# A change to a kernel

A Trainium2 kernel in raw Bass. Each change is traced through the code before it is run; then its result is given, and at the end why.

## The inputs

From the reference program:

~~~python
kernel_name = 'mk_adaln_d2_jaxref_r4_bd8e20'
~~~

The reference program's inputs, by name, type and shape:

~~~text
L0_attn_x: float32 [4, 1024, 256]
L0_attn_Wq: float32 [256, 256]
L0_attn_bq: float32 [256]
L0_attn_Wk: float32 [256, 256]
L0_attn_bk: float32 [256]
L0_attn_Wv: float32 [256, 256]
L0_attn_bv: float32 [256]
L0_attn_Wbeta: float32 [16, 256]
L0_attn_bbeta: float32 [16]
L0_attn_Wo: float32 [256, 256]
L0_attn_bo: float32 [256]
L0_attn_wq_conv: float32 [256, 4]
L0_attn_bq_conv: float32 [256]
L0_attn_wk_conv: float32 [256, 4]
L0_attn_bk_conv: float32 [256]
L0_attn_wv_conv: float32 [256, 4]
L0_attn_bv_conv: float32 [256]
L0_attn_norm_w: float32 [16]
L0_ffn_router_w: float32 [256, 16]
L0_ffn_wg_r: float32 [16, 256, 64]
L0_ffn_wu_r: float32 [16, 256, 64]
L0_ffn_wd_r: float32 [16, 64, 256]
L0_ffn_wg_s: float32 [2, 256, 128]
L0_ffn_wu_s: float32 [2, 256, 128]
L0_ffn_wd_s: float32 [2, 128, 256]
L0_c: float32 [4, 256]
L0_wmod: float32 [256, 1536]
L1_attn_W_in: float32 [256, 256]
L1_attn_b_in: float32 [256]
L1_attn_W_qkva: float32 [2048, 256]
L1_attn_b_qkva: float32 [2048]
L1_attn_W_y: float32 [256, 512]
L1_attn_b_y: float32 [256]
L1_attn_W_out: float32 [256, 256]
L1_attn_b_out: float32 [256]
L1_attn_h0_re: float32 [8, 32, 32]
L1_attn_h0_im: float32 [8, 32, 32]
L1_ffn_uzman_embeddings: float32 [8, 256]
L1_ffn_W1: float32 [8, 256, 1024]
L1_ffn_b1: float32 [8, 1024]
L1_ffn_W2: float32 [8, 1024, 256]
L1_ffn_b2: float32 [8, 256]
L1_ffn_onbellek_durumu: float32 [8]
L1_c: float32 [4, 256]
L1_wmod: float32 [256, 1536]
~~~

## The kernel

This version passes the check below. Parts that the changes do not touch are left out, as marked.

~~~python
import itertools
from contextlib import ExitStack
import numpy as np
import concourse.bass as bass
from concourse import mybir
F32 = mybir.dt.float32
I32 = mybir.dt.int32
U32 = mybir.dt.uint32
ALU = mybir.AluOpType
ACT = mybir.ActivationFunctionType
AX = mybir.AxisListType
P = 128
# ... lines 13 to 15 left out
NSEG = L // SEG
# ... lines 17 to 46 left out
CH = 32
# ... lines 48 to 55 left out
    at = 0
# ... lines 57 to 64 left out
    at = 0
# ... lines 66 to 73 left out
class Signal:
    def __init__(self, handle, rest, nxt, pre):
        self.handle, self.rest, self.nxt, self.pre, self.count = handle, rest, nxt, pre, 0
    def base(self, seg):
        return self.rest * max(seg, 0) + self.nxt * min(max(seg + 1, 0), NSEG) + self.pre * min(max(seg - PRE, 0), NSEG)
def build(nc, ins, out):
    with ExitStack() as ctx:
# ... lines 81 to 98 left out
        before = sb("before", [P, P])
# ... lines 100 to 158 left out
        PX, _ = carve(13312, [P, KC, B, PAST + SEG])
# ... lines 160 to 163 left out
        EXP, _ = carve(0, [P, 4, KC, B, SEG])
        Q_next, _ = carve(0, [P, KC, B, SEG])
        XX, _ = carve(4096, [P, 2, NCH, H0, HD0])
        WT, _ = carve(6144, [P, KC, NCH, SEG])
# ... lines 168 to 173 left out
        Nsub, _ = carve(14000, [P, 2, CH, CH])
        sub_prod, _ = carve(16048, [P, 2, CH * CH])
        Usub, _ = carve(20480, [P, 2, CH, CH])
# ... lines 177 to 197 left out
        def level_table(hg, lev):
            n = NT >> lev
            if lev == LEVELS:
                return totals[:, hg]
            return TTs[hg] if lev == 0 else wides[hg][:, :, NT - 2 * n:NT - n]
        K2s = (K2a, xn[:, :, :].rearrange("p b d -> p (b d)").rearrange("p (r b t) -> p r b t", r=2, b=B))
        t1, o = carve(o, [P, 2, NT])
        t2, o = carve(o, [P, 2, NT])
        raws = [TTb[:, i] for i in range(HG)]
        u1, u2 = [hT[:, k].rearrange("p b t -> p (b t)").rearrange("p (r t) -> p r t", r=2) for k in range(KC)]
        score, o = carve(o, [P, HP, B, 2, SEG])
        scores = ([score[:, h] for h in range(HP)],
                  [ring[:, i, :].rearrange("p (b r t) -> p b r t", b=B, r=2) for i in (0, 1, 3, 4)])
        score_pairs = ([score[:, 2 * i:2 * i + 2] for i in range(2)],
                       [ring[:, 3 * i:3 * i + 2, :].rearrange("p h (b r t) -> p h b r t", b=B, r=2) for i in range(2)])
        nears = [v.rearrange("p (h b r t) -> p h b r t", h=HP, b=B, r=2)
                 for v in (h_tok[:, :, :].rearrange("p b d -> p (b d)"), y2_flat[:, 2 * NT:4 * NT])]
        first_raws = [score[:, :, :, :, SEG - BLK + i * BLK // 2:SEG - BLK + (i + 1) * BLK // 2] for i in range(HG)]
        Hx, o = carve(o, [P, B, 2, HP, 2 * HD1])
        KTs = [k2[:, :, :, :].rearrange("p r b t -> p (r b t)").rearrange("p (b r c) -> p b r c", b=B, r=2) for k2 in K2s]
        sqh, _ = carve(12288, [P, KC, B, SEG])
        rt, o = carve(19480, [P, 16, B, E1])
        rs, o = carve(o, [P, 24, B])
        o = 0
        w1, o = carve(o, [P, 2, 2, SLOT])
        w2, o = carve(o, [P, 2, 2, SLOT])
        b1, o = carve(o, [P, 2, HT1])
        b2, o = carve(o, [P, 2, D])
        h_rows, o = carve(o, [P, 2, 2, D])
        h_cols, o = carve(o, [P, 2, KC, T1])
        hid1, o = carve(o, [P, 2, HT1, T1])
        y_rows, o = carve(o, [P, 2, 2, D])
        plan, o = carve(o, [P, 8, TILES1 * E1])
        zeros, o = carve(o, [P, 2, D])
        x_of, o = carve(o, [P, 3, B, D])
        o = 0
        y_of, o = carve(o, [P, 3, 2, B, D])
        mixed, o = carve(o, [P, 3, B, D])
        banks_ = ctx.enter_context(nc.psum_tensor("banks", [P, 8, 512], F32))
        bank = [banks_[:, i, :] for i in range(8)]
        signals = []
        def signal(name, rest=0, nxt=0, pre=0):
            s = Signal(ctx.enter_context(nc.semaphore(name)), rest, nxt, pre)
            signals.append(s)
            return s
        tables_in = signal("tables_in")
        silu_done = signal("silu_done")
        mod_cols = signal("mod_cols")
        mod_rows = signal("mod_rows")
        mod_rows_taken = signal("mod_rows_taken")
        emb_sq = signal("emb_sq")
        emb_sum = signal("emb_sum")
        emb_root = signal("emb_root")
        started = signal("started")
        seg_open = signal("seg_open")
        x_in = signal("x_in", rest=16)
        x_next_in = signal("x_next_in", pre=16)
        x_out = signal("x_out", rest=16)
        ring_in = [signal(f"ring_in{i}", rest=16 * len(range(i, EXPERT_AT, SLOTS))) for i in range(SLOTS)]
        h_out = signal("h_out", rest=16 * 2 * B)
        n_out = signal("n_out", nxt=16)
        n_in = signal("n_in", nxt=32)
        u_out = signal("u_out", nxt=16)
        u_in = signal("u_in", nxt=64)
        dve_step = signal("dve_step", rest=222, nxt=13, pre=36)
        pre_var = signal("pre_var", pre=1)
        pre_rows = signal("pre_rows", pre=1)
        rank_read = signal("rank_read", rest=1)
        ln_var_ok = signal("ln_var_ok", rest=3)
        xn_ok = signal("xn_ok", rest=3)
        px_free = signal("px_free", pre=6)
        conv_ok = signal("conv_ok", pre=3)
        kp_ok = signal("kp_ok", pre=2)
        na_ok = signal("na_ok", nxt=16)
# ... lines 272 to 277 stand in the diff
        on_ok = signal("on_ok", nxt=2)
        logit_sub = signal("logit_sub", rest=1)
        comb_ok = signal("comb_ok", rest=1)
        comb_copied = signal("comb_copied", rest=1)
        hid0_ok = signal("hid0_ok", rest=10)
        res_taken = signal("res_taken")
        x_done = signal("x_done", rest=6)
        mag_ok = signal("mag_ok", rest=2)
        k_neg = signal("k_neg")
        v3_ok = signal("v3_ok", rest=4)
        a_ok = signal("a_ok", rest=16)
        q_ready = signal("q_ready", rest=16)
        q_neg = signal("q_neg", rest=2)
        masked = signal("masked", rest=10)
        block_ok = signal("block_ok", rest=10)
        state_ok = signal("state_ok", rest=2)
        hsq_ok = signal("hsq_ok", rest=1)
        rt_var = signal("rt_var", rest=1)
        rt_gap = signal("rt_gap", rest=1)
        hot_ok = signal("hot_ok", rest=1)
        pos_ok = signal("pos_ok", rest=1)
        h_tok_ok = signal("h_tok_ok", rest=2)
        ln_tr = signal("ln_tr", rest=3)
        pre_tr = signal("pre_tr", pre=2)
        proj = signal("proj", pre=6)
        k_tok_mm = signal("k_tok_mm", pre=2)
        v_tok_mm = signal("v_tok_mm", pre=2)
        beta_mm = signal("beta_mm", pre=1)
        nrm = signal("nrm", pre=2)
        kpT_mm = signal("kpT_mm", pre=2)
        gram_mm = signal("gram_mm", nxt=2)
        tx_mm = signal("tx_mm", nxt=1)
        wt_mm = signal("wt_mm", nxt=2)
        ws_mm = signal("ws_mm", nxt=8)
        su_mm = signal("su_mm", nxt=8)
        az_mm = signal("az_mm", nxt=1)
        ot_mm = signal("ot_mm", nxt=2)
        res = signal("res", rest=6)
        router = signal("router", rest=2)
        comb_tr = signal("comb_tr", rest=1)
        gate_mm = signal("gate_mm", rest=10)
        up_mm = signal("up_mm", rest=10)
        down0_used = signal("down0_used", rest=2)
        u_mm = signal("u_mm", rest=2)
        plane_mm = signal("plane_mm", rest=12)
        v_mm = signal("v_mm", rest=4)
        scored = signal("scored", rest=16)
        y_mm = signal("y_mm", rest=4)
        kt_mm = signal("kt_mm", rest=8)
        r_mm = signal("r_mm", rest=2)
        y3_mm = signal("y3_mm", rest=2)
        h_tok_mm = signal("h_tok_mm", rest=2)
        rank_mm = signal("rank_mm", rest=1)
        act_step = signal("act_step")
        pre_root = signal("pre_root", pre=1)
        pre_hT = signal("pre_hT", pre=1)
        k_root = signal("k_root", pre=1)
        q_root = signal("q_root", pre=1)
        ln_root = signal("ln_root", rest=3)
        hT_ok = signal("hT_ok", rest=3)
        px_ok = signal("px_ok", pre=6)
        beta_ok = signal("beta_ok", pre=1)
        sq_ok = signal("sq_ok", pre=4)
        par_ok = signal("par_ok", pre=4)
        k_tok_ok = signal("k_tok_ok", pre=2)
        v_tok_ok = signal("v_tok_ok", pre=2)
        kpT_ok = signal("kpT_ok", pre=2)
        root = signal("root", nxt=1)
        xx_ok = signal("xx_ok", nxt=4)
        wt_ok = signal("wt_ok", nxt=2)
        o_sq = signal("o_sq", nxt=2)
        ot_ok = signal("ot_ok", nxt=2)
        exp_ok = signal("exp_ok", rest=1)
        sg_ok = signal("sg_ok", rest=10)
        u_ok = signal("u_ok", rest=2)
        plane_ok = signal("plane_ok", rest=12)
        mag_root = signal("mag_root", rest=2)
        hx_ok = signal("hx_ok", rest=16)
        laid = signal("laid", rest=4)
        laid_middle = signal("laid_middle", rest=2)
        y2_ok = signal("y2_ok", rest=4)
        kt_ok = signal("kt_ok", rest=8)
        y3_ok = signal("y3_ok", rest=2)
        rt_root = signal("rt_root", rest=1)
        rt_exp = signal("rt_exp", rest=1)
        zeroed = signal("zeroed", rest=6)
        k_ready = signal("k_ready", rest=14)
        numbered = signal("numbered")
        plan_ok = signal("plan_ok")
        spots_ok = signal("spots_ok")
        zero_out = signal("zero_out")
        w1_in = [signal(f"w1_in{i}") for i in range(2)]
        w2_in = [signal(f"w2_in{i}") for i in range(2)]
        rows_in = [signal(f"rows_in{i}") for i in range(2)]
        y_out = [signal(f"y_out{i}") for i in range(2)]
        turned = signal("turned")
        cols_ok = signal("cols_ok")
        h1_mm = signal("h1_mm")
        hid1_ok = signal("hid1_ok")
        down_mm = signal("down_mm")
        y_ok = signal("y_ok")
        y_back = [signal(f"y_back{i}") for i in range(3)]
        x_back = [signal(f"x_back{i}") for i in range(3)]
        mixed_ok = signal("mixed_ok")
        mixed_out = [signal(f"mixed_out{i}") for i in range(3)]
        last = {}
        def up(s, who=None):
            s.count += 1
            if who is not None:
                last[who] = s
            return s.handle, 1
        def up16(s):
            s.count += 16
            return s.handle, 16
        def counted(seg, mine):
            for s in mine:
                assert s.count == s.base(seg + 1)
        def turns(turn):
            for seg in range(PRE, NSEG):
                turn(seg, seg >= 0, -1 <= seg < NSEG - 1, seg + 2 < NSEG)
        n_d = nc.dram_tensor("n_d", (NCH, CH, H0 * B, CH), F32, kind="Internal").ap()
        u_d = nc.dram_tensor("u_d", (2, H0 * B, 2, CH, CH), F32, kind="Internal").ap()
        h_d = nc.dram_tensor("h_d", (E1 * REGION + T1, D), F32, kind="Internal").ap()
        y_d = nc.dram_tensor("y_d", (TILES1 * T1, D), F32, kind="Internal").ap()
        x_d = nc.dram_tensor("x_d", (NSEG, P, B, D), F32, kind="Internal").ap()
        x_seg = ins["x"].rearrange("b (s p) d -> s p b d", p=SEG)
        out_seg = out.rearrange("b (s p) d -> s p b d", p=SEG)
        block = ctx.enter_context(nc.Block())
        TABLES = [(w_qkv, "w_qkv"), (w_beta, "w_beta"), (w_o, "w_o"), (w_router, "w_router"), (w_in, "w_in"),
                  (w_out, "w_out"), (w_emb, "w_emb"),
                  (cols, "cols"), (c_cols, "c_cols")]
        wmod = [arena[:, 12288 + i * KC * 1536:12288 + (i + 1) * KC * 1536].rearrange("p (k n) -> p k n", k=KC)
                for i in range(2)]
        masks = arena[:, 9216:9216 + LEVELS * 64]
        apart = arena[:, 4608:4608 + P].bitcast(I32)
        counting = arena[:, 5120:5120 + TILES1].bitcast(I32)
        @block.sync
        def _(sp):
            for t, name in TABLES:
                sp.dma_start(t[:], ins[name]).then_inc(tables_in.handle, 16)
            sp.dma_start(rows[:, :], ins["rows"].partition_broadcast(P)).then_inc(tables_in.handle, 16)
            m0, m1 = CONSTS["masks"][0], CONSTS["sel"][0]
            sp.dma_start(consts[:, 0:m0], ins["consts"][:, 0:m0]).then_inc(tables_in.handle, 16)
            sp.dma_start(consts[:, m0:], ins["consts"][:, m1:]).then_inc(tables_in.handle, 16)
            sp.dma_start(masks, ins["consts"][:, m0:m1]).then_inc(tables_in.handle, 16)
            for i in range(2):
                sp.dma_start(wmod[i], ins["wmod"][i]).then_inc(tables_in.handle, 16)
            for g in range(HG):
                for b in range(B):
                    sp.dma_start(H3[:, g, b, 1:3], ins["h0"][:, g]).then_inc(tables_in.handle, 16)
            def turn(seg, rest, nxt, pre):
                def at(s, k):
                    return s.handle, s.base(seg) + k
                if seg == PRE:
                    sp.wait_ge(started.handle, 4)
                    sp.sem_inc(seg_open.handle, 1)
                def load_next():
                    sp.dma_start(X_next, x_seg[seg + 2:seg + 3].rearrange("a p b d -> (a p) b d")).then_inc(*up16(x_next_in))
                if pre and not rest:
                    if nxt:
                        sp.wait_ge(pre_tr.handle, pre_tr.base(seg - 1) + KC)
                    load_next()
                def load(n):
                    if n >= SLOTS:
                        was = n - SLOTS
                        if was < DOWN0_AT:
                            free = at(up_mm, 2 * was + 2)
                        elif was < V_AT:
                            d = was - DOWN0_AT
                            free = at(down0_used, d + 1) if d + 1 < len(DOWN0) else at(res, 4)
                        elif was < QKA_AT:
                            free = at(v_mm, B)
                        elif was < Y_AT:
                            free = at(plane_mm, 4 * (was - QKA_AT + 1))
                        else:
                            free = at(y3_mm, KC)
                        sp.wait_ge(*free)
                    sp.dma_start(ring[:, n % SLOTS, :], ins["w_ring"][n]).then_inc(*up16(ring_in[n % SLOTS]))
                if rest:
                    here = x_seg[seg:seg + 1]
                    sp.wait_ge(x_out.handle, x_out.base(seg))
                    if seg > 0:
                        sp.wait_ge(xn_ok.handle, xn_ok.base(seg - 1) + 3)
                    sp.dma_start(X[:, :, :], here.rearrange("a p b d -> (a p) b d")).then_inc(*up16(x_in))
                    for n in range(SLOTS):
                        load(n)
                if nxt:
                    sp.wait_ge(*at(na_ok, 16))
                    sp.dma_start(n_d.rearrange("c s g t -> (c s) (g t)"),
                                 NA[:, 0].rearrange("p h b t -> p (h b t)")).then_inc(*up16(n_out))
                    sp.wait_ge(*at(n_out, 16))
                    for half in range(2):
                        src = n_d[2 * half:2 * half + 2].rearrange("c s g t -> g (c s) t")
                        sp.dma_start(Nsub[64 * half:64 * half + 64].rearrange("p c s t -> p (c s) t"), src)\
# ... lines 472 to 475 left out
                if nxt:
                    sp.wait_ge(*at(sub_ok, 1))
                    sp.dma_start(u_d.rearrange("a g c s t -> (a g) (c s t)"),
                                 Usub.rearrange("p c s t -> p (c s t)")).then_inc(*up16(u_out))
# ... lines 480 to 550 left out
        def _(act):
# ... lines 552 to 559 left out
            act.sem_inc(started.handle, 1)
            def turn(seg, rest, nxt, pre):
                def at(s, k):
                    return s.handle, s.base(seg) + k
                def settle():
                    s = last[me]
                    act.wait_ge(s.handle, s.count)
# ... lines 567 to 840 left out
                act.sem_inc(started.handle, 1)
# ... lines 842 to 853 left out
        def _(dve):
# ... lines 855 to 863 left out
            once(dve.memset(Usub, 0.0))
            once(dve.memset(Usub.rearrange("p c s t -> p c (s t)")[:, :, 0:CH * CH:CH + 1], 1.0))
# ... lines 866 to 873 left out
            dve.tensor_tensor(c_wide, c_wide, silu_c[:, :, :, :].rearrange("p a k b -> p (a k b)").unsqueeze(2)
                              .to_broadcast([P, 2 * KC * B, P]), ALU.mult).then_inc(emb_sq.handle, 1)
# ... lines 876 to 884 left out
            dve.sem_inc(mod_cols.handle, 1)
# ... lines 886 to 892 left out
                once(dve.scalar_tensor_tensor(g, half_t, -1.0, g, ALU.add, ALU.mult))
            for n in range(NCH):
                blk = slice(BLK * n, BLK * n + BLK)
                once(dve.tensor_copy(near_masks[blk, 0:BLK], ident[blk, blk]))
                once(dve.tensor_copy(near_masks[blk, BLK:].rearrange("p (l j) -> p l j", l=INNER),
                                     masks.rearrange("p (l j) -> p l j", l=LEVELS)
                                     [blk, 0:INNER, BLK // 2 * n:BLK // 2 * n + BLK // 2]))
            dve.wait_ge(numbered.handle, 2)
            once(dve.tensor_scalar(before[:, :], apart, 0.0, None, ALU.is_gt))
            once(dve.tensor_copy(tile_no[:, :], counting))
            once(dve.tensor_scalar(region[:, :], tile_no[:, 0:E1], float(REGION), None, ALU.mult))
            once(dve.tensor_scalar(step16[:, :], tile_no[:, 0:16], float(T1), None, ALU.mult))
            dve.wait_ge(numbered.handle, 2 + NCH)
            once(dve.tensor_scalar(causal[:, 0], near[:, :], 0.0, -1.0, ALU.is_lt, ALU.mult))
            once(dve.tensor_scalar(causal[:, 1], near[:, :], 0.0, None, ALU.is_ge))
            for e in range(2):
                once(dve.tensor_reduce(parity[:, e:e + 1], const("ones16")[:, HD0 * e:P:2 * HD0], AX.X, ALU.add))
            once(dve.tensor_copy(bb_wide[:, :], col("bbeta")[0:H0].to_broadcast([H0, P])))
            for k in range(KC):
                once(dve.tensor_scalar(w_o[:, k], w_o[:, k], col("norm_w"), None, ALU.mult))
            once(dve.tensor_copy(next_row[:, :], region[:, :]))
            dve.sem_inc(started.handle, 1)
            def turn(seg, rest, nxt, pre):
                def at(s, k):
                    return s.handle, s.base(seg) + k
                def settle():
                    s = last[me]
                    dve.wait_ge(s.handle, s.count)
                def step(ins_):
                    ins_.then_inc(*up(dve_step, me))
                    settle()
                def norm_sums(rows_, ready):
                    if me in last:
                        settle()
                    for b in range(B):
                        ins_ = dve.bn_stats(ln_stats[:, b, :], rows_[:, b, :])
                    step(ins_)
                    for b in range(B):
                        ins_ = dve.bn_aggr(ln_mv[:, b, :], ln_stats[:, b, :])
                    step(ins_)
                    dve.tensor_scalar(ln_var[:, :], ln_mv[:, :, 1], 1e-5, None, ALU.add).then_inc(*up(ready, me))
                def norm_rows(rows_, out_, done):
                    step(dve.reciprocal(ln_rstd[:, :], ln_std[:, :]))
                    for b in range(B):
                        ins_ = dve.tensor_scalar(out_[:, b, :], rows_[:, b, :], ln_mv[:, b, 0:1], ln_rstd[:, b:b + 1],
                                                 ALU.subtract, ALU.mult)
                    ins_.then_inc(*up(done, me))
                def layer_norm(n):
                    norm_sums(X, ln_var_ok)
                    dve.wait_ge(*at(ln_root, n + 1))
                    norm_rows(X, xn, xn_ok)
                def next_norm():
                    dve.wait_ge(*at(x_next_in, 16))
                    norm_sums(X_next, pre_var)
                    dve.wait_ge(*at(pre_root, 1))
                    norm_rows(X_next, X_next, pre_rows)
                def residual(n, banks, blk, which, bias):
                    for j in range(2):
                        two = slice(2 * j, 2 * j + 2)
                        dve.wait_ge(*at(res, 2 * n + j + 1))
                        y = bank[banks[j]][:, :].rearrange("p (b d) -> p b d", b=2)
                        g = gates[:, blk, which, two]
                        if bias is None:
                            step(dve.tensor_tensor(xn[:, two], y, g, ALU.mult))
                        else:
                            step(dve.tensor_tensor(xn[:, two], y, row(bias).unsqueeze(1).to_broadcast([P, 2, D]),
                                                   ALU.add))
                            step(dve.tensor_tensor(xn[:, two], xn[:, two], g, ALU.mult))
                        dve.tensor_tensor(X[:, two], X[:, two], xn[:, two], ALU.add).then_inc(*up(x_done, me))
                if seg == PRE:
                    dve.wait_ge(seg_open.handle, 1)
                def flat4(v):
                    return v.rearrange("p k b h -> p (k b h)")
                def substitute(first, end):
# ... lines 967 to 973 stand in the diff
                    q = slice(CH * c, CH * c + CH)
                    for k in range(KC):
                        dve.wait_ge(*at(ws_mm, KC * c + k + 1))
                        dve.tensor_tensor(Zc[q, k].rearrange("p j (h e) -> p j h e", e=HD0),
                                          XX[q, 0, :, k * HC:(k + 1) * HC],
                                          bank[6 + k][q, :].rearrange("p (j h e) -> p j h e", j=NCH, e=HD0), ALU.subtract)\
                           .then_inc(*up(z_ok, me))
                def chunk_state(c):
                    for k in range(KC):
                        dve.wait_ge(*at(su_mm, KC * c + k + 1))
                        step(dve.tensor_tensor(S_add[:, k], bank[6 + k][:, :].rearrange("p (b j) -> p b j", b=B),
                                               const("ones16").unsqueeze(1).to_broadcast([P, B, P]), ALU.mult))
                        dve.tensor_tensor(S0[:, k], S0[:, k], S_add[:, k], ALU.add).then_inc(*up(s_ok, me))
                def conv(i, first, end):
                    z = CONV_ORDER[i]
                    y = (Kc, Q_next, Vc)[z]
                    if first == 0:
                        for k in range(KC):
                            ins_ = dve.tensor_copy(PX[:, k, :, 0:PAST], past[:, z * KC + k])
                        step(ins_)
                    else:
                        settle()
                    for tap in range(first, end):
                        out_ = Qc if z == 1 and tap == TAPS - 1 else y
                        for k in range(KC):
                            n = z * KC + k
                            if tap == 0:
                                dve.wait_ge(*at(px_ok, i * KC + k + 1))
                                ins_ = dve.tensor_scalar(y[:, k], PX[:, k, :, 0:SEG], col("w_conv", 4 * n),
                                                         col("bqkv_conv", n), ALU.mult, ALU.add)
                            else:
                                dve.wait_ge(dve_step.handle, dve_step.count - 1)
                                ins_ = dve.scalar_tensor_tensor(out_[:, k], PX[:, k, :, tap:tap + SEG],
                                                                col("w_conv", 4 * n + tap), y[:, k], ALU.mult, ALU.add)
                            ins_.then_inc(*up(dve_step, me))
                    if end == TAPS:
                        settle()
                        for k in range(KC):
                            dve.tensor_copy(past[:, z * KC + k], PX[:, k, :, SEG:]).then_inc(*up(px_free, me))
                        dve.sem_inc(*up(conv_ok))
                def scaled_keys():
                    dve.wait_ge(*at(k_root, 1))
                    rk = flat4(norms[:, 0])
                    step(dve.tensor_scalar(rk, rk, 1e-6, None, ALU.add))
                    step(dve.reciprocal(rk, rk))
                    dve.wait_ge(*at(beta_ok, 1))
                    step(dve.tensor_tensor(flat4(beta_n[:, :, :, :]), rk, rk, ALU.mult))
                    step(dve.tensor_tensor(flat4(beta_n[:, :, :, :]), flat4(beta_n[:, :, :, :]), flat4(beta_t[:, :, :, :]),
                                           ALU.mult))
                    dve.wait_ge(*at(k_tok_ok, 2))
                    for k in range(KC):
                        dve.tensor_tensor(Kp[:, k].rearrange("p b (h d) -> p b h d", d=HD0),
                                          VK[:, 1, :, k * P:(k + 1) * P].rearrange("p b (h d) -> p b h d", d=HD0),
                                          beta_n[:, k].unsqueeze(3).to_broadcast([P, B, HC, HD0]), ALU.mult)\
                           .then_inc(*up(kp_ok, me))
                def query_norms():
                    dve.wait_ge(*at(q_root, 1))
                    rq = flat4(norms[:, 1])
                    step(dve.tensor_scalar(rq, flat4(q_norm[:, :, :, :]), 1e-6, None, ALU.add))
                    step(dve.reciprocal(rq, rq))
                def masked_gram(k):
                    for g in range(4):
                        dve.wait_ge(*at(gram_mm, k + 1))
                        for x in range(2):
                            dve.tensor_tensor(NA[:, x, k * HC + 2 * g:k * HC + 2 * g + 2],
                                              bank[GRAM_BANKS[k][g]][:, :]
                                              .rearrange("p (b x e t) -> p x e b t", b=B, x=2, e=2)[:, x],
                                              causal[:, x].unsqueeze(1).unsqueeze(1).to_broadcast([P, 2, B, CH]), ALU.mult)\
                               .then_inc(*up(na_ok, me))
                def delta_out():
                    dve.wait_ge(*at(o_sq, KC))
                    rq = flat4(norms[:, 1])
                    total, var, root_, f = [flat4(o_sum[:, i]) for i in range(4)]
                    step(dve.tensor_reduce(total, Osq.rearrange("p k b h e -> p (k b h) e"), AX.X, ALU.add))
# ... lines 1048 to 1053 left out
                    for k in range(KC):
                        dve.tensor_tensor(On[:, k].rearrange("p b h e -> p (b h) e"),
                                          bank[4 + k][:, :].rearrange("p (g e) -> p g e", e=HD0),
                                          o_sum[:, 3, k].rearrange("p b h -> p (b h)").unsqueeze(2)
                                          .to_broadcast([P, B * HC, HD0]), ALU.mult).then_inc(*up(on_ok, me))
# ... lines 1059 to 1069 left out
                if rest:
                    def wide(v, n):
                        return v.unsqueeze(2).to_broadcast([P, B, n])
                    def pick(best, hot, scores, tie, rev, s1, s2, m):
# ... lines 1074 to 1081 left out
                        step(dve.tensor_tensor(s2, s1, rev.unsqueeze(1).to_broadcast([P, B, n]), ALU.mult))
# ... lines 1083 to 1128 left out
                    if nxt:
                        substitute(SUB_STEPS[-1], CH)
                        dve.sem_inc(*up(sub_ok))
                    flat = "p r b t -> p r (b t)"
                    def twice(v):
                        return v.unsqueeze(1).to_broadcast([P, 2, v.shape[-1]])
                    def take_scores(hg, k):
# ... lines 1136 to 1140 left out
                        if k == 0:
                            dve.copy_predicated(
                                near_score.rearrange("p h b r t -> p h (b r) t"),
                                near_masks[:, 0:BLK].bitcast(I32).unsqueeze(1).unsqueeze(1).to_broadcast([P, HP, 2 * B, BLK]),
                                banks_[:, 4 * hg:4 * hg + HP, 0:2 * B * BLK].rearrange("p h (g t) -> p h g t", g=2 * B))\
                                .then_inc(*up(masked, me))
                        elif k == 1:
                            dve.wait_ge(*at(block_ok, hg + 1))
                            dve.copy_predicated(
                                near_score.rearrange("p h b r (j two) -> p (h b r) j two", two=2)[:, :, :, 1],
                                allow.rearrange("p n m -> p (n m)").unsqueeze(1).to_broadcast([P, HP * 2 * B, width]),
                                first_raws[hg].rearrange("p h b r t -> p (h b r) t")).then_inc(*up(masked, me))
                        else:
                            dve.wait_ge(*at(block_ok, 2 * (k - 1) + hg + 1))
                            dve.copy_predicated(
                                near_score.rearrange("p h b r (n two m) -> p (h b r) n two m", two=2, m=m)[:, :, :, 1],
                                allow.unsqueeze(1).to_broadcast([P, HP * 2 * B, width // m, m]),
                                raws[hg].rearrange("p (g n m) -> p g n m", n=width // m, m=m)).then_inc(*up(masked, me))
                    def state_step(hg):
                        total = level_table(hg, LEVELS)
                        dve.wait_ge(*at(r_mm, hg + 1))
                        settle()
# ... lines 1163 to 1174 left out
                    for hg in range(HG):
# ... lines 1176 to 1178 left out
                        settle()
                        step(dve.tensor_tensor(t1[:, :, :], a2, a2, ALU.mult))
                        dve.tensor_tensor(t1[:, 0], t1[:, 0], t1[:, 1], ALU.add).then_inc(*up(mag_ok, me))
                        settle()
# ... lines 1183 to 1187 left out
                        settle()
                    for hg in range(HG):
# ... lines 1190 to 1199 left out
                        settle()
                    for lev, hg in itertools.product(range(LEVELS), range(HG)):
# ... lines 1202 to 1210 left out
                        def over(v):
                            return v.unsqueeze(1).unsqueeze(3).to_broadcast([P, 2, B * nb, m])
# ... lines 1213 to 1228 left out
                        settle()
# ... lines 1230 to 1236 left out
                        settle()
# ... lines 1238 to 1243 left out
                elif nxt:
# ... lines 1245 to 1247 left out
                    dve.sem_inc(*up(sub_ok))
# ... lines 1249 to 1288 left out
                if rest:
# ... lines 1290 to 1294 left out
                    step(dve.tensor_tensor(rt[:, 5], sim, emb_rnorm[:, :].unsqueeze(1).to_broadcast([P, B, E1]), ALU.mult))
                    step(dve.tensor_tensor(rt[:, 5], rt[:, 5], wide(rs[:, 5], E1), ALU.mult))
                    step(dve.tensor_scalar(rt[:, 6], row("cache").unsqueeze(1).to_broadcast([P, B, E1]), 0.1, None,
# ... lines 1298 to 1308 left out
                    dve.sem_inc(*up(hot_ok))
# ... lines 1310 to 1314 left out
                if rest:
                    dve.wait_ge(*at(rank_mm, 1))
                    ranks = rt[:, 14:16].rearrange("p a b e -> p (a b e)")[:, 0:(B + 1) * E1]
                    settle()
                    dve.tensor_copy(ranks, bank[1][:, 0:(B + 1) * E1]).then_inc(*up(rank_read, me))
                    settle()
                    step(dve.tensor_tensor(rt[:, 12], ranks[:, 0:B * E1].rearrange("p (b e) -> p b e", b=B),
                                           next_row[:, :].unsqueeze(1).to_broadcast([P, B, E1]), ALU.add))
# ... lines 1323 to 1339 left out
                settle()
# ... lines 1341 to 1344 left out
                dve.sem_inc(started.handle, 1)
# ... lines 1346 to 1354 left out
            count, tiles, end = plan[:, 1, 0:E1], plan[:, 1, E1:2 * E1], plan[:, 1, 2 * E1:3 * E1]
# ... lines 1356 to 1358 left out
            plan_step(dve.tensor_tensor(count, next_row[:, :], region[:, :], ALU.subtract))
            over = wide[:, 0:E1 * 16].rearrange("p (e j) -> p e j", e=E1)
            plan_step(dve.tensor_tensor(over, count.unsqueeze(2).to_broadcast([P, E1, 16]),
                                        step16[:, :].unsqueeze(1).to_broadcast([P, E1, 16]), ALU.is_gt))
# ... lines 1363 to 1365 left out
            plan_step(dve.tensor_tensor(ends, tile_no[:, 0:E1].unsqueeze(1).to_broadcast([P, E1, E1]),
                                        tile_no[:, 0:E1].unsqueeze(2).to_broadcast([P, E1, E1]), ALU.is_le))
            plan_step(dve.tensor_tensor(upto, ends,
                                        tiles.unsqueeze(1).to_broadcast([P, E1, E1]), ALU.mult))
            plan_step(dve.tensor_reduce(end, upto, AX.X, ALU.add))
            done_ = wide.rearrange("p (i e) -> p i e", e=E1)
            plan_step(dve.tensor_tensor(done_, tile_no[:, :].unsqueeze(2).to_broadcast([P, TILES1, E1]),
                                        end.unsqueeze(1).to_broadcast([P, TILES1, E1]), ALU.is_ge))
            plan_step(dve.tensor_reduce(expert, done_, AX.X, ALU.add))
            plan_step(dve.tensor_tensor(done_, done_, tiles.unsqueeze(1).to_broadcast([P, TILES1, E1]), ALU.mult))
            plan_step(dve.tensor_reduce(first, done_, AX.X, ALU.add))
            plan_step(dve.tensor_scalar(dummy, expert, float(E1), None, ALU.is_ge))
            plan_step(dve.tensor_tensor(local, tile_no[:, :], first, ALU.subtract))
            plan_step(dve.scalar_tensor_tensor(local, dummy, 1.0, local, ALU.is_lt, ALU.mult))
            plan_step(dve.tensor_scalar(h_row, expert, float(REGION), None, ALU.mult))
            plan_step(dve.scalar_tensor_tensor(h_row, local, float(T1), h_row, ALU.mult, ALU.add))
            plan_step(dve.tensor_scalar(safe, expert, float(E1 - 1), None, ALU.min))
            plan_step(dve.tensor_copy(plan_i[0:1, 0], safe[0:1]))
            plan_step(dve.tensor_copy(plan_i[0:1, 1], h_row[0:1]))
            dve.tensor_copy(pad_i[0:1, :], next_row[0:1, :]).then_inc(*up(plan_ok))
            plan_step(dve.tensor_tensor(shift, end, tiles, ALU.subtract))
            plan_step(dve.scalar_tensor_tensor(shift, shift, float(T1), region[:, :], ALU.mult, ALU.subtract))
            plan_step(dve.tensor_tensor(jump[:, 1:], shift[:, 1:], shift[:, 0:E1 - 1], ALU.subtract))
            spots = where[:, :, :, :].rearrange("p s k b -> p (s k b)")
            moved, part = plan[:, 3, 0:NSEG * 2 * B], plan[:, 4, 0:NSEG * 2 * B]
            plan_step(dve.tensor_copy(moved, spots))
            for e in range(1, E1):
                plan_step(dve.tensor_scalar(part, spots, float(REGION * e), jump[:, e:e + 1], ALU.is_ge, ALU.mult))
                plan_step(dve.tensor_tensor(moved, moved, part, ALU.add))
            dve.tensor_copy(y_at[:, :, :, :].rearrange("p s k b -> p (s k b)"), moved).then_inc(*up(spots_ok))
            def columns(i):
                dve.wait_ge(turned.handle, i + 1)
                if i >= 2:
                    dve.wait_ge(h1_mm.handle, 4 * (i - 1))
                dve.tensor_copy(h_cols[:, i % 2].rearrange("p k t -> p (k t)"), bank[6 + i % 2][:, :]).then_inc(*up(cols_ok))
            for i in range(2):
                columns(i)
            for i in range(TILES1):
                if i + 2 < TILES1:
                    columns(i + 2)
                dve.wait_ge(down_mm.handle, i + 1)
                if i >= 2:
                    dve.wait_ge(y_out[i % 2].handle, 16 * (i // 2))
                dve.tensor_tensor(y_rows[:, i % 2], bank[4 + i % 2][:, :].rearrange("p (j d) -> p j d", j=2),
                                  b2[:, i % 2].unsqueeze(1).to_broadcast([P, 2, D]), ALU.add).then_inc(*up(y_ok))
            for s in range(NSEG):
                dve.wait_ge(y_back[s % 3].handle, 16 * 2 * B * (s // 3 + 1))
                if s >= 3:
                    dve.wait_ge(mixed_out[s % 3].handle, 16 * (s // 3))
                m = mixed[:, s % 3]
                for b in range(B):
                    ins_ = dve.tensor_scalar(m[:, b], y_of[:, s % 3, 0, b], share[:, s, 0, b:b + 1], None, ALU.mult)
                plan_step(ins_)
                for b in range(B):
                    ins_ = dve.scalar_tensor_tensor(m[:, b], y_of[:, s % 3, 1, b], share[:, s, 1, b:b + 1], m[:, b],
                                                    ALU.mult, ALU.add)
                plan_step(ins_)
                plan_step(dve.tensor_tensor(m, m, gates[:, 1, 1], ALU.mult))
                dve.wait_ge(x_back[s % 3].handle, 16 * (s // 3 + 1))
                dve.tensor_tensor(m, m, x_of[:, s % 3], ALU.add).then_inc(*up(mixed_ok))
        @block.gpsimd
        def _(pool):
            me = "pool"
            pool.iota(apart, [[1, P]], base=0, channel_multiplier=-1).then_inc(numbered.handle, 1)
            pool.iota(counting, [[1, TILES1]], base=0, channel_multiplier=0).then_inc(numbered.handle, 1)
            for c in range(NCH):
                pool.wait_ge(numbered.handle, 2 + c)
                pool.iota(near[CH * c:CH * c + CH, :], [[1, CH]], base=0, channel_multiplier=-1).then_inc(numbered.handle, 1)
            pool.sem_inc(started.handle, 1)
            def turn(seg, rest, nxt, pre):
                def at(s, k):
                    return s.handle, s.base(seg) + k
                def settle():
                    s = last[me]
                    pool.wait_ge(s.handle, s.count)
                if nxt:
# ... lines 1442 to 1453 stand in the diff
                    pool.memset(Hx[:, :, :, :, :].rearrange("p b r h j -> p (b r h j)"), 0.0).then_inc(*up(zeroed, me))
                    for near_score in nears[1:]:
                        pool.memset(near_score.rearrange("p h b r t -> p (h b r t)"), 0.0).then_inc(*up(zeroed, me))
                    pool.memset(score[:, :, :, :, :].rearrange("p h b r t -> p (h b r t)"), 0.0).then_inc(*up(zeroed, me))
                    pool.wait_ge(*at(plane_mm, 6 * HG))
                    pool.wait_ge(*at(v_mm, B))
                    for pair in score_pairs[1]:
                        pool.memset(pair.rearrange("p h b r t -> p h (b r t)"), 0.0).then_inc(*up(zeroed, me))
                    settle()
                    pool.wait_ge(*at(h_tok_ok, 2))
                    pool.wait_ge(*at(pos_ok, 1))
                    for k in range(2):
                        for b in range(B):
                            spot = bass.IndirectOffsetOnAxis(ap=pos_now[:, k * B + b:k * B + b + 1], axis=0)
                            pool.indirect_dma_start(out=h_d, out_offset=spot, in_=h_tok[:, b, :], in_offset=None)\
                                .then_inc(h_out.handle, 16)
                    pool.wait_ge(h_out.handle, h_out.base(seg + 1))
                else:
                    pool.wait_ge(seg_open.handle, 1)
                if me in last:
                    settle()
                counted(seg, [zeroed, sub_mul])
                pool.sem_inc(started.handle, 1)
            turns(turn)
            pool.wait_ge(spots_ok.handle, 1)
            for s in range(2):
                pool.wait_ge(y_out[s].handle, 16 * len(range(s, TILES1, 2)))
            for s in range(NSEG):
                if s >= 3:
                    pool.wait_ge(mixed_ok.handle, s - 2)
                for k in range(2):
                    for b in range(B):
                        spot = bass.IndirectOffsetOnAxis(ap=y_at[:, s, k, b:b + 1], axis=0)
                        pool.indirect_dma_start(out=y_of[:, s % 3, k, b], out_offset=None, in_=y_d, in_offset=spot)\
                            .then_inc(*up16(y_back[s % 3]))
        @block.tensor
        def _(pe):
            NTAB = 16 * (len(TABLES) + 6 + HG * B)
            mm = pe.matmul
            pe.wait_ge(tables_in.handle, NTAB)
            pe.wait_ge(emb_sq.handle, 2)
            esq = arena[:, 4096:4096 + KC * E1].rearrange("p (k e) -> p k e", k=KC)
            for k in range(KC):
                i_ = mm(bank[1][:, 0:E1], const("ones"), esq[:, k], start=(k == 0), stop=(k == KC - 1))
            i_.then_inc(emb_sum.handle, 1)
            for blk in range(2):
                for w, src in enumerate((0, 1, 3, 4)):
                    for kc in range(KC):
                        at_ = ((blk * 4 + w) * KC + kc) * B
                        for k in range(KC):
                            i_ = mm(bank[0][:, at_:at_ + B], wmod[blk][:, k, src * D + kc * P:src * D + kc * P + P],
                                    silu_c[:, blk, k, :], start=(k == 0), stop=(k == KC - 1))
            i_.then_inc(mod_cols.handle, 1)
            pe.wait_ge(mod_cols.handle, 2)
            c_wide = arena[:, 0:2 * KC * B * P].rearrange("p (a k b j) -> p a k b j", a=2, k=KC, b=B)
            for i in range(8):
                blk, g = i // 4, (i // 2) % 2
                for j in range(2):
                    b = 2 * (i % 2) + j
                    for k in range(KC):
                        src = (2 + 3 * g) * D
                        i_ = mm(bank[i][:, j * D:(j + 1) * D], c_wide[:, blk, k, b], wmod[blk][:, k, src:src + D],
                                start=(k == 0), stop=(k == KC - 1))
                i_.then_inc(mod_rows.handle, 1)
            pe.sem_inc(started.handle, 1)
            def turn(seg, rest, nxt, pre):
                def at(s, k):
                    return s.handle, s.base(seg) + k
                def rhs(t, k):
                    return t[:, k].rearrange("p b t -> p (b t)")
                def was(s, k):
                    return s.handle, s.base(seg - 1) + k
                def turn_rows(n, base=0):
                    pe.wait_ge(*at(xn_ok, n + 1))
# ... lines 1528 to 1970 left out
                pe.sem_inc(started.handle, 1)
# ... lines 1972 to 2100 left out
~~~

## The check

Each version is built for the chip and then run in the instruction-level simulator with its race detector on. The run must end, and the outputs must be finite and agree with the reference within bounds. A version can fail by a data race, a semaphore race, a deadlock, NaN or inf, wrong values, a read of memory that it has not written, or a refusal by the build. The simulator fills memory that was never written with NaN and refuses most reads of bytes that still belong to an earlier tile.

## Change 1, to the kernel above

~~~diff
--- before.py
+++ after.py
@@ -272,6 +272,7 @@
         sub_ok = signal("sub_ok", nxt=1)
         sub_mul = signal("sub_mul", nxt=62)
         sub_sum = signal("sub_sum", nxt=62)
+        own_mul = signal("own_mul")
         z_ok = signal("z_ok", nxt=8)
         s_ok = signal("s_ok", nxt=8)
         o_var = signal("o_var", nxt=1)
@@ -967,7 +968,14 @@
                     for t in range(first, end):
                         for c in range(2):
                             part = sub_prod[:, c, 0:t * t].rearrange("p (j s) -> p j s", s=t)
-                            dve.wait_ge(*at(sub_mul, 2 * (t - 1) + c + 1))
+                            if c and not rest:
+                                settle()
+                                dve.tensor_tensor(part, Usub[:, c, 0:t, 0:t],
+                                                  Nsub[:, c, t, 0:t].unsqueeze(1).to_broadcast([P, t, t]), ALU.mult)\
+                                    .then_inc(*up(own_mul, me))
+                                settle()
+                            else:
+                                dve.wait_ge(*at(sub_mul, 2 * (t - 1) + c + 1))
                             dve.tensor_reduce(Usub[:, c, 0:t, t], part, AX.X, ALU.add).then_inc(*up(sub_sum, me))
                     settle()
                 def chunk_rows(c):
@@ -1442,12 +1450,15 @@
                     pool.wait_ge(*at(n_in, n_in.nxt))
                     for t in range(1, CH):
                         for c in range(2):
-                            if t > 1:
+                            if t > 1 and (rest or not c):
                                 pool.wait_ge(*at(sub_sum, 2 * (t - 2) + c + 1))
                             part = sub_prod[:, c, 0:t * t].rearrange("p (j s) -> p j s", s=t)
-                            pool.tensor_tensor(part, Usub[:, c, 0:t, 0:t],
-                                               Nsub[:, c, t, 0:t].unsqueeze(1).to_broadcast([P, t, t]), ALU.mult)\
-                                .then_inc(*up(sub_mul, me))
+                            if c and not rest:
+                                pool.sem_inc(*up(sub_mul))
+                            else:
+                                pool.tensor_tensor(part, Usub[:, c, 0:t, 0:t],
+                                                   Nsub[:, c, t, 0:t].unsqueeze(1).to_broadcast([P, t, t]), ALU.mult)\
+                                    .then_inc(*up(sub_mul, me))
                 if rest:
                     pool.wait_ge(*(at(sub_ok, 1) if nxt else at(ln_var_ok, 2)))
                     pool.memset(nears[0].rearrange("p h b r t -> p (h b r t)"), 0.0).then_inc(*up(zeroed, me))
~~~

### Trace

1. The diff by hunk.
 - Hunk 1 adds the semaphore `own_mul` (rest=0, nxt=0, pre=0).
 - Hunk 2, DVE `substitute`: in a turn with `rest` false and `c == 1`, DVE settles, multiplies `Usub[:, 1]` by `Nsub[:, 1, t]` into `sub_prod[:, 1]`, increments `own_mul`, settles and reduces. Otherwise it waits on `sub_mul` as before.
 - Hunk 3, Pool: in the same turns the `sub_sum` wait for `c == 1` is dropped, and the c=1 multiply becomes `pool.sem_inc(*up(sub_mul))`.

2. Which turns are affected? `turns` gives `nxt` as `-1 <= seg < NSEG - 1` and `rest` as `seg >= 0`. So `nxt` without `rest` holds at seg -1 alone. At every seg from 0 on, both engines take the old paths. `rest` is the parameter of `turn` on both engines, so they pick the same branch. At seg -1 `base` is rest\*0 + nxt\*0 for `sub_mul` and `sub_sum` (pre is 0), so waits there count from 0.

3. Is `own_mul` consistent with the bookkeeping? It gets one `up` per t, so 31 in all if `first..end` covers 1..31. The DVE call at seg -1 is left out (lines 1245 to 1247). `at(own_mul, ...)` is never used; only `settle()` reads it, as `s.handle, s.count`. With `me` as the DVE key, `last[me]` is `own_mul` right after the multiply, so the second settle waits for that multiply. DVE is its only incrementer, and each value is waited for before the next increment. The printed signals number fewer than the 256 on the core, of which some are reserved. This closes.

4. Do the counts of `sub_mul` still agree with nxt=62? Pool runs t = 1..31 with two increments each: 31 from multiplies and 31 from `sem_inc`, which is 62. `counted(seg, [zeroed, sub_mul])` holds. `sub_sum` still has 62 increments from DVE. Deadlock through counts does not arise: at t=2, c=0 Pool needs `sub_sum` 1, which DVE's first reduce gives; at t=31 it needs 2\*29+1 = 59, the c=0 reduce of t=30.

5. DVE's own c=1 chain.
 - At t=1: the c=0 reduce gives `sub_sum` 1; settle waits for 1; multiply into `sub_prod[:, 1, 0:1]`; settle on `own_mul` 1; reduce into `Usub[:, 1, 0:1, 1]`, `sub_sum` 2.
 - At t=2: the c=0 reduce makes `sub_sum` 3; settle waits for 3, so the c=1 reduce of t=1 has also completed, since VectorE is strict FIFO and these are its increments. The multiply then reads the new column of `Usub[:, 1]` and overwrites the product already consumed.
 - At t=31 the settle is on 61, the same shape.
 The read-after-write hazards inside DVE are covered. Operands are SBUF float tensors starting at partition 0, legal for `tensor_tensor`.

6. Does DVE read `Nsub[:, 1]` before the load lands? DVE itself has no printed wait on `n_in` here. Its only printed order is the preceding c=0 wait on `sub_mul`, whose increments come from Pool after `pool.wait_ge(*at(n_in, n_in.nxt))`, that is 32, both 64-partition halves. Either kind of Pool increment follows that wait in the queue, so the load is ordered before the DVE read.

7. Does Pool lose an order it needs by skipping the c=1 `sub_sum` wait? Its c=0 multiply at t reads `Usub[:, 0, 0:t, 0:t]` and overwrites `sub_prod[:, 0]`. The kept wait `2 * (t - 2) + 1` is exactly the c=0 reduce of t-1, which wrote column t-1 and consumed the old product. Pool no longer touches the c=1 half at this turn. This closes.

8. What does each wait on `sub_mul` now mean? At t, c=0, DVE waits for 2(t-1)+1. Pool's stream at t=1 is:
 `tensor_tensor(...).then_inc(*up(sub_mul, me))`, raising the count on completion;
 `pool.sem_inc(*up(sub_mul))`, a sequencer operation.
 Between them there is no settle and no wait, since the c=1 wait was removed by `(rest or not c)`. The Trainium skill's page on PSUM says that semaphore operations run on the sequencer, which waits only for earlier instructions to be dispatched, so a trailing increment is not a completion signal. The `sem_inc` can therefore land first.

9. Run that order at t=1. `sub_mul` goes 0 to 1 by `sem_inc` while the c=0 multiply is still in flight. DVE's `wait_ge(sub_mul, 1)` is met, and `dve.tensor_reduce(Usub[:, 0, 0:1, 1], part)` reads `sub_prod[:, 0, 0:1]` while Pool may be writing it. The multiply later takes the count to 2. Value 1 can be reached by either of two increments that nothing orders.

10. A middle trip, t=16: all increments for t ≤ 15 have made 30 if complete. DVE waits for 31. Pool, after `sub_sum` ≥ 29, issues a 16x16 multiply and at once the `sem_inc`. Again either one makes 31. At t=31 the wait is 61, with the same pair. The larger the product, the longer the multiply is still running when the bare increment fires.

11. Could something else close it? DVE's c=1 branch waits on `sub_sum` and `own_mul`, never on `sub_mul`, and it lies after the reduce. Pool's next wait, `sub_sum` 2(t-2)+1, comes after the `sem_inc`. Other printed bare increments, such as `dve.sem_inc(*up(sub_ok))` after the settle ending `substitute`, follow a wait for the producer; this one has none. The old code had both increments on Pool multiplies, so it lacked this ambiguity.

12. Weighing. Data order in the DVE chain, the counts and the load order hold. The fault is the unordered pair of increments on `sub_mul`, present from the first trip of seg -1. Its consequence is also an unordered read of `sub_prod[:, 0]` (B), or NaN or wrong numbers, but the wait that two different increments can meet comes before that read. The forecast is a semaphore race.

Verdict before the run: it fails with a semaphore race (chance of passing: 7 in 100).

### Result

The version failed with a semaphore race.

~~~text
SemaphoreRace: DVE (I-6791) waits for semaphore $134 sub_mul >= 1, which can be met by Pool (I-14921) (incremented it to 1) and also by Pool (I-14922) (incremented it to 2): on hardware the wait may pass after either.
~~~

## Trying a fix

Steps 8 and 9 found this fault: Pool I-14921 is likely the t=1 multiply, I-14922 the bare `pool.sem_inc(*up(sub_mul))`, and DVE I-6791 the wait for 1. The repair here holds back the increment until the multiply's own has arrived; Pool's `settle()` waits for exactly that.

~~~diff
--- before.py
+++ after.py
@@ -1455,4 +1455,5 @@
                             part = sub_prod[:, c, 0:t * t].rearrange("p (j s) -> p j s", s=t)
                             if c and not rest:
+                                settle()
                                 pool.sem_inc(*up(sub_mul))
                             else:
~~~

At each t the added `settle()` waits for `sub_mul` at 2(t-1)+1, the count DVE waits for, so the bare increment comes after all those that DVE counts. The next multiply follows the `sub_sum` wait, hence DVE's wait. Totals stay 62, and the new wait needs only Pool's own earlier increments, so no deadlock arises. The remaining risk is a fault hidden in the left-out lines around the seg -1 call; the printed order of `Usub`, `Nsub` and `sub_prod` speaks against it. Chance of passing: 91 in 100.

The patched version passed the check.

The run confirms that `settle()` ahead of the bare increment removes the race and that the totals and the left-out call at seg -1 still fit; the patched version was not run on a chip. It cures the fault. It gives up no overlap between multiplies: Pool's next multiply waits on `sub_sum` for a reduce that already needs this one. The bare increment could equally stand behind that `sub_sum` wait, which follows DVE's wait; the last trip has no such wait after it, so its increment would need one of its own behind the loop.

## Why change 1 failed

A wait for at least a count tolerates an increment that could meet it in place of one that it counted only if that one is ordered after the wait or after the counted ones. This is the rule of the check's semaphore race; the Trainium skill's PSUM page says why the bare increment is not ordered after the multiply's, and no wait on Pool between the two puts it after DVE's wait. Before the change both increments were attached to Pool multiplies. By that page a chip could be harmed too: DVE could reduce `sub_prod[:, 0]` before Pool wrote it (not run).

The trace in hindsight. The forecast was right, and steps 8 and 9 decided it. If I-14921 is the multiply, the run took the two increments in the opposite order to the one step 9 walked through; the ambiguity is the same.

Step 8 has one false reason: for the t=1 stream it says there is no wait "since the c=1 wait was removed by `(rest or not c)`". At t=1 the old `if t > 1` gave no wait either; what changed there is that the second increment no longer rides on a multiply.

Step 11 says too much of the other printed bare increments: `pool.sem_inc(started.handle, 1)` behind the last `pool.iota` and `pe.sem_inc(started.handle, 1)` behind the last `mod_rows` matmul follow no wait for those instructions. They raise `started`, which those instructions do not raise, so the verdict does not rest on that claim.

The second fault named, the unordered read of `sub_prod[:, 0]`, is absent from the patched version. Step 3 rested on the left-out call at seg -1; the patched version's pass shows that `own_mul` and the counts hold there.

To carry over. When a compute instruction that signalled a semaphore is replaced by a bare `sem_inc` to keep the count, check whether that increment can land before a still-running instruction that raises the same semaphore, and so meet its wait.
